# A change to a kernel

A Trainium2 kernel in raw Bass. Each change is traced through the code before it is run; then its result is given, and at the end why.

## The reference

~~~python
import numpy as np
import jax
import jax.numpy as jnp
def _softmax(x, axis=-1):
    return jax.nn.softmax(x, axis=axis)
def _gelu(x):
    return jax.nn.gelu(x, approximate=True)
def _silu(x):
    return jax.nn.silu(x)
def _sigmoid(x):
    return jax.nn.sigmoid(x)
def _layernorm(x, axis=-1, eps=1e-05):
    m = jnp.mean(x, axis=axis, keepdims=True)
    v = jnp.var(x, axis=axis, keepdims=True)
    return (x - m) / jnp.sqrt(v + eps)
def _scatter_add(tgt, idx, src, axis=0):
    return tgt.at[idx].add(src)
def _segment_sum(src, seg, n):
    return jax.ops.segment_sum(src, seg, n)
kernel_name = 'mk_adj_resnorm_d1_adj_r2_64b2d9'
def setup_inputs(seed: int=0):
    np.random.seed(seed)
    _w = jnp.asarray
    def _rec_inputs():
        import jax
        import jax.numpy as jnp
        _gk = jax.random.key(seed)
        x = -0.0002928 + 1 * jax.random.normal(jax.random.fold_in(_gk, 1), (8192, 256), jnp.float32)
        _a = jax.random.bernoulli(jax.random.fold_in(_gk, 2), 0.000244141, (8192, 8192))
        _a = jnp.logical_or(_a, jnp.eye(8192, dtype=bool))
        _af = _a.astype(jnp.float32)
        _af = _af * jax.random.uniform(jax.random.fold_in(_gk, 3), (8192, 8192), jnp.float32, 0.05, 1)
        adj = _af
        return (x, adj)
    x, adj = _rec_inputs()
    def _L0_gnn_setup():
        import jax, jax.numpy as jnp
        import numpy as np
        def _bin_sign(v):
            return jnp.sign(v)
        def _bin_sign_z(v):
            return jnp.maximum(jnp.sign(v), 0.0)
        key = jax.random.key(seed)
        k1, k2, k3 = jax.random.split(key, 3)
        N, D_IN, D_OUT = (4096, 256, 256)
        x = jax.random.normal(k1, (N, D_IN), dtype=jnp.float32)
        support = jax.random.uniform(k2, (N, N), dtype=jnp.float32)
        weight = jax.random.normal(k3, (D_OUT, D_IN), dtype=jnp.float32)
        return {'x': x, 'support': support, 'weight': weight}
    _L0_gnn_all = _L0_gnn_setup()
    _L0_gnn_in = {k: v for k, v in _L0_gnn_all.items() if k in ('weight',)}
    del _L0_gnn_all
    return {'x': x, 'adj': adj, 'L0_gnn_weight': _L0_gnn_in['weight']}
def reference(x, adj, L0_gnn_weight):
    import jax
    import jax.numpy as jnp
    def _L0_gnn_ref(x, support, weight):
        import jax, jax.numpy as jnp
        import numpy as np
        def _bin_sign(v):
            return jnp.sign(v)
        def _bin_sign_z(v):
            return jnp.maximum(jnp.sign(v), 0.0)
        bw = _bin_sign(weight)
        ba = _bin_sign_z(x)
        xw = ba @ bw.T
        out = support @ xw
        return jax.nn.relu(out)
    x = _layernorm(x + _L0_gnn_ref(x, adj, L0_gnn_weight), axis=-1)
    return x
_drawn_inputs = setup_inputs
def setup_inputs(seed=0):
    import zlib
    import numpy as np
    out = dict(_drawn_inputs(seed))
    spreads = {}
    factors = {}
    for name, (base, spread) in spreads.items():
        noise = np.random.default_rng([zlib.crc32(name.encode()), seed]).standard_normal(out[name].shape)
        drawn = base * np.exp(spread * noise) if base else spread * noise
        out[name] = jnp.asarray(drawn.astype(out[name].dtype))
    for name, factor in factors.items():
        out[name] = (out[name] * factor).astype(out[name].dtype)
    return out
~~~

## The kernel

This version passes the check below.

~~~python
import concourse.bass as bass
from concourse import mybir
from contextlib import ExitStack
P = 128
Q = 32
G = P // Q
BANK = 512
def build(nc, x, adj, w, out):
    f32, f32r, bf16 = mybir.dt.float32, mybir.dt.float32r, mybir.dt.bfloat16
    ALU = mybir.AluOpType
    ACT = mybir.ActivationFunctionType
    N, D = x.shape
    MB = BANK
    NT = MB // Q
    MT = MB // P
    NBLK = N // MB
    DH = D // P
    SLOTS = 4
    CH = 8
    KC = N // CH
    KG = KC // G
    KB = KG // Q
    NCHUNK = NBLK * CH
    UK = 2
    UE = UK * MB
    UPC = KB // UK
    UB = CH * UPC
    UNITS = NBLK * UB
    RING = 6
    V_UNITS = 10
    TP = 4
    EPS = 1e-5
    GK = 4
    GROUPS = CH * KB // GK
    UPG = GK // UK
    STEP_BUFS = 2
    EARLY_CASTS = 3
    C4 = D // G
    MEANS_AT, VARS_AT = 8, 16
    TAIL = 4
    HALF = MB // 2
    PIECES = [(NBLK - 1, range(0, MT // 2))] + [(NBLK + i, range(m, m + 1)) for i, m in enumerate(range(MT // 2, MT))]
    kinds = ["V" if n * V_UNITS % UB < V_UNITS else "P" for n in range(UB)] * NBLK
    kinds[1] = "V"
    kinds[UPC * 3:UPC * 3 + 2] = "VP"
    before = {k: [0] * (UNITS + 1) for k in "PV"}
    for n, kind in enumerate(kinds):
        for k in "PV":
            before[k][n + 1] = before[k][n] + (k == kind)
    assert "VV" not in "".join(kinds[1:]) and kinds[-1] == "P"
    def ordinal(n):
        return before[kinds[n]][n]
    HALVED = 3
    UPFRONT = 4
    X_PIECES = [(g * GK, GK) for g in range(HALVED * UPC // UPG)] + [(c * KB, KB) for c in range(HALVED, CH)]
    def piece_of_group(g):
        return [i for i, (first, count) in enumerate(X_PIECES) if first <= g * GK < first + count][0]
    def piece_of_chunk(c):
        return X_PIECES.index((c * KB, KB))
    adj_v = adj.rearrange("(b t i) (c g k) -> b c g i t k", t=NT, i=Q, c=CH, g=G)
    x_turn = x.rearrange("(c g b j) d -> c g j b d", c=CH, g=G, b=KB)
    x_quads = x.rearrange("(b t r) (q c) -> b q r t c", t=NT, r=Q, q=G)
    out_quads = out.rearrange("(b t r) (q c) -> b q r t c", t=NT, r=Q, q=G)
    x_rows = x.rearrange("(b m p) d -> b p m d", m=MT, p=P)
    out_rows = out.rearrange("(b m p) d -> b p m d", m=MT, p=P)
    w_rows = w.rearrange("(a p) i -> p a i", p=P)
    ctx = ExitStack()
    with ctx:
        def sb(name, shape, dt):
            return ctx.enter_context(nc.sbuf_tensor(name, shape, dt))
        def sem(name):
            return ctx.enter_context(nc.semaphore(name))
        with nc.sbuf_tensor("x_sb", [P, CH * KB, D], f32) as x_sb:
            pass
        xw = sb("xw", [P, CH * KB, D], f32r)
        raw = sb("raw", [P, SLOTS, NT * KG], f32)
        turned = sb("turned", [P, TP, UE], f32)
        hi = sb("hi", [P, RING, UE], f32r)
        lo = sb("lo", [P, RING, UE], f32r)
        rows = sb("rows", [P, MT, D], f32)
        rows_e = sb("rows_e", [P, NT, C4], f32)
        relu = sb("relu", [P, DH, MB], f32)
        ident = sb("ident", [P, P], f32)
        ident_b = sb("ident_b", [P, P], bf16)
        stats = sb("stats", [P, MT, 6], f32)
        mv = sb("mv", [P, MT, 2], f32)
        std = sb("std", [P, MT], f32)
        rstd = sb("rstd", [P, MT], f32)
        shift = sb("shift", [P, MT], f32)
        quad = sb("quad", [P, Q], f32)
        quads = sb("quads", [P, P], f32)
        stats_q = sb("stats_q", [P, NT, 6], f32)
        dev_q = sb("dev_q", [P, NT, 2], f32)
        sq_q = sb("sq_q", [P, NT, 2], f32)
        std_q = sb("std_q", [P, NT], f32)
        rstd_q = sb("rstd_q", [P, NT], f32)
        shift_q = sb("shift_q", [P, NT], f32)
        eps = sb("eps", [P, 1], f32)
        warm = sb("warm", [P, 1], f32)
        rows_q = [rows_e[:], rows[:].rearrange("p m d -> p (m d)").rearrange("p (t c) -> p t c", t=NT)]
        flat = [t.rearrange("p a b -> p (a b)") for t in (relu[:], rows[:])]
        cast_x = flat[0].bitcast(bf16).rearrange("p (s k d) -> p s k d", s=STEP_BUFS, k=GK)
        step_xT = flat[1].bitcast(bf16).rearrange("p (s k a n) -> p s k a n", s=2, k=GK, a=DH)
        w_sb, w_neg = (flat[1][:, i * DH * D:(i + 1) * DH * D].rearrange("p (a i) -> p a i", a=DH) for i in range(2))
        sign_w = rows_e[:].rearrange("p t c -> p (t c)").bitcast(bf16)[:, 0:DH * D].rearrange("p (a i) -> p a i", a=DH)
        sign_wT = sb("sign_wT", [P, DH, D], bf16)
        ps = ctx.enter_context(nc.psum_tensor("ps", [P, 8 * BANK], f32))
        acc = [[ps[:, (2 * h + a) * BANK:(2 * h + a + 1) * BANK] for a in range(DH)] for h in range(2)]
        pair = [ps[:, 2 * h * BANK:(2 * h + 2) * BANK].rearrange("p (a t r) -> p a t r", a=DH, t=NT) for h in range(2)]
        sum_means, sum_vars = (ps[:, b * BANK:b * BANK + NT] for b in (6, 7))
        back = ps[:, 6 * BANK:8 * BANK].rearrange("p (m d) -> p m d", m=MT)
        turned_v = ps[:, 4 * BANK:6 * BANK]
        tail = [[ps[:, b * BANK:b * BANK + HALF] for b in banks] for banks in ((0, 1), (4, 5))]
        ps_xw = ps[:, 2 * BANK:4 * BANK].rearrange("p (k d) -> p k d", k=GK)
        ps_xT = [ps[:, b * BANK:(b + 1) * BANK].bitcast(bf16).rearrange("p (k a n) -> p k a n", k=GK, a=DH)
                 for b in (6, 7)]
        ps_wT = ps[:, 4 * BANK:5 * BANK].bitcast(bf16)[:, 0:DH * D].rearrange("p (a d) -> p a d", a=DH)
        w_loaded = sem("w_loaded")
        x_loaded = [sem(f"x_loaded{i}") for i in range(len(X_PIECES))]
        halves_loaded = [sem(f"halves_loaded{i}") for i in range(2 * HALVED)]
        adj_loaded = [sem(f"adj_loaded{s}") for s in range(SLOTS)]
        quads_loaded = [sem(f"quads_loaded{i}") for i in range(2)]
        quads_stored = [sem(f"quads_stored{i}") for i in range(2)]
        rows_loaded = sem("rows_loaded")
        rows_stored = sem("rows_stored")
        zeroed = sem("zeroed")
        eps_set = sem("eps_set")
        idents_made = sem("idents_made")
        w_negs = sem("w_negs")
        signs_made = sem("signs_made")
        signs_turned = sem("signs_turned")
        signs_copied = sem("signs_copied")
        first_cast = sem("first_cast")
        pool_casts = sem("pool_casts")
        casts_made = sem("casts_made")
        casts_turned = sem("casts_turned")
        steps_made = sem("steps_made")
        xw_made = sem("xw_made")
        xw_copied = sem("xw_copied")
        units_turned = sem("units_turned")
        his_made = sem("his_made")
        p_los_made = sem("p_los_made")
        v_los_made = sem("v_los_made")
        units_used = sem("units_used")
        tail_sums = sem("tail_sums")
        mains_copied = sem("mains_copied")
        sums_joined = sem("sums_joined")
        sums_turned = sem("sums_turned")
        quad_made = sem("quad_made")
        quads_made = sem("quads_made")
        means_summed = sem("means_summed")
        devs_made = sem("devs_made")
        squares_made = sem("squares_made")
        parts_made = sem("parts_made")
        vars_summed = sem("vars_summed")
        relus_turned = sem("relus_turned")
        sums_made = sem("sums_made")
        stats_made = sem("stats_made")
        mvs_made = sem("mvs_made")
        stds_made = sem("stds_made")
        rstds_made = sem("rstds_made")
        shifts_made = sem("shifts_made")
        blocks_done = sem("blocks_done")
        tile_done = sem("tile_done")
        tile_stored = sem("tile_stored")
        last_piece_done = sem("last_piece_done")
        block = ctx.enter_context(nc.Block())
        LOWER, UPPER = range(0, G // 2), range(G // 2, G)
        def raw_view(ch):
            return raw[:, ch % SLOTS, :].rearrange("p (t k) -> p t k", t=NT)
        def start_chunk(eng, ch, quadrants):
            for g in quadrants:
                eng.dma_start(raw_view(ch)[g * Q:(g + 1) * Q],
                              adj_v[ch // CH, ch % CH, g]).then_inc(adj_loaded[ch % SLOTS], 16)
        def start_half(eng, i, quadrants):
            ch, t0 = i // 2, i % 2 * NT // 2
            for g in quadrants:
                eng.dma_start(raw_view(ch)[g * Q:(g + 1) * Q, t0:t0 + NT // 2],
                              adj_v[0, ch, g, :, t0:t0 + NT // 2]).then_inc(halves_loaded[i], 16)
        def start_x(eng, i, quadrants):
            first, count = X_PIECES[i]
            c, k = first // KB, first % KB
            for g in quadrants:
                eng.dma_start(x_sb[g * Q:(g + 1) * Q, first:first + count],
                              x_turn[c, g, :, k:k + count]).then_inc(x_loaded[i], 16)
        def issue_at(ch, half):
            if ch == 3:
                return 6 + half
            early = 4 + 2 * half if ch < CH else max(CH + 3 - ch, 0) + half
            return UPC * (ch - SLOTS + 1) + early
        def x_at(c, half):
            return {3: 4 + half, 4: 8}.get(c, UPC * c - 9)
        def start_upfront(eng, side):
            for i in range(1, UPFRONT):
                start_x(eng, i, side)
                if i < UPFRONT - 1:
                    start_half(eng, i, side)
        def start_rest_of_halved(eng, n, side):
            if n == 0:
                start_half(eng, 3, side)
            if n == 1:
                start_x(eng, 4, side)
            if n == 2:
                start_half(eng, 4, side)
            if n == 3:
                start_x(eng, 5, side)
                start_half(eng, 5, side[0:1])
            if n == 4:
                start_half(eng, 5, side[1:2])
        def load_quads(eng, b, side):
            if b >= 2:
                eng.wait_ge(quads_stored[b % 2], b // 2 * G * 16)
            elif b == 0:
                eng.wait_ge(signs_turned, 1)
            else:
                eng.wait_ge(xw_made, GROUPS)
            for q in side:
                eng.dma_start(rows_q[b % 2][q * Q:(q + 1) * Q], x_quads[b, q]).then_inc(quads_loaded[b % 2], 16)
        def store_quads(eng, b, side):
            eng.wait_ge(blocks_done, b + 1)
            for q in side:
                eng.dma_start(out_quads[b, q], rows_q[b % 2][q * Q:(q + 1) * Q]).then_inc(quads_stored[b % 2], 16)
        @block.sync
        def _(sp):
            sp.dma_start(w_sb[:, 0], w_rows[:, 0]).then_inc(w_loaded, 16)
            start_x(sp, 0, LOWER)
            start_half(sp, 0, LOWER)
            start_upfront(sp, LOWER)
            for n in range(UPC + 1):
                sp.wait_ge(units_turned, n + 1)
                start_rest_of_halved(sp, n, LOWER)
            def load_chunk(ch):
                if ch >= SLOTS:
                    sp.wait_ge(units_turned, (ch - SLOTS + 1) * UPC)
                start_chunk(sp, ch, LOWER)
            for c in range(HALVED, CH):
                for half in range(2):
                    sp.wait_ge(units_turned, x_at(c, half) + 1)
                    start_x(sp, piece_of_chunk(c), LOWER[half:half + 1])
                for half in range(2):
                    sp.wait_ge(units_turned, issue_at(c, half) + 1)
                    start_chunk(sp, c, LOWER[half:half + 1])
            for b in range(1, NBLK):
                for c in range(CH):
                    load_chunk(b * CH + c)
                    if c == 0:
                        load_quads(sp, b - 1, LOWER)
                    if c == 3 and b >= 2:
                        store_quads(sp, b - 2, LOWER)
            sp.wait_ge(quads_stored[1], (NBLK - 1) // 2 * G * 16)
            sp.dma_start(rows[:], x_rows[NBLK - 1]).then_inc(rows_loaded, 16)
            store_quads(sp, NBLK - 2, LOWER)
            for b, ms in PIECES[0], PIECES[2]:
                if b == NBLK - 1:
                    sp.wait_ge(blocks_done, NBLK)
                else:
                    sp.wait_ge(last_piece_done, 1)
                sp.dma_start(out_rows[NBLK - 1, :, ms[0]:ms[-1] + 1],
                             rows[:, ms[0]:ms[-1] + 1]).then_inc(rows_stored, 16)
            sp.wait_ge(rows_stored, 2 * 16)
            for i in range(2):
                sp.wait_ge(quads_stored[i], (NBLK - i) // 2 * G * 16)
            sp.wait_ge(tile_stored, 16)
        @block.gpsimd
        def _(pool):
            pool.memset(eps[:], EPS).then_inc(eps_set, 1)
            pool.memset(ident[:], 0.0).then_inc(zeroed, 1)
            pool.memset(ident_b[:], 0.0).then_inc(zeroed, 1)
            pool.wait_ge(zeroed, 2)
            for m in (ident, ident_b):
                pool.affine_select(out=m[:], in_=m[:], compare_op=ALU.not_equal, fill=1.0, base=0,
                                   pattern=[[-1, P]], channel_multiplier=1).then_inc(idents_made, 1)
            for g in range(1, EARLY_CASTS):
                pool.wait_ge(x_loaded[g], G * 16)
                if g >= STEP_BUFS:
                    pool.wait_ge(casts_turned, g - STEP_BUFS + 1)
                pool.tensor_copy(cast_x[:, g % STEP_BUFS], x_sb[:, g * GK:(g + 1) * GK]).then_inc(pool_casts, 1)
            for n in range(UNITS):
                if kinds[n] == "P":
                    pool.wait_ge(his_made, n + 1)
                    pool.tensor_tensor(lo[:, n % RING], turned[:, ordinal(n) % TP], hi[:, n % RING].bitcast(f32),
                                       ALU.subtract).then_inc(p_los_made, 1)
        @block.scalar
        def _(act):
            def cast(n):
                act.wait_ge(x_loaded[piece_of_group(n)], G * 16)
                act.wait_ge(casts_turned, n - STEP_BUFS + 1)
                act.activation(cast_x[:, n % STEP_BUFS], x_sb[:, n * GK:(n + 1) * GK],
                               ACT.Copy).then_inc(casts_made, 1)
            def copy_xw(n):
                act.wait_ge(xw_made, n + 1)
                act.activation(xw[:, n * GK:(n + 1) * GK], ps_xw, ACT.Copy).then_inc(xw_copied, 1)
            def make_hi(n):
                act.wait_ge(units_turned, n + 1)
                if n >= RING:
                    act.wait_ge(units_used, n - RING + 1)
                src = turned[:, ordinal(n) % TP] if kinds[n] == "P" else turned_v
                act.activation(hi[:, n % RING], src, ACT.Copy).then_inc(his_made, 1)
            def make_std(n, ms):
                act.wait_ge(mvs_made, n - NBLK + 2)
                act.activation(std[:, ms], mv[:, ms, 1], ACT.Sqrt, bias=eps[:]).then_inc(stds_made, 1)
            def normalise(n, m, last):
                act.wait_ge(shifts_made, n + 1)
                done = act.activation(rows[:, m], rows[:, m], ACT.Identity,
                                      bias=shift[:, m:m + 1], scale=rstd[:, m:m + 1])
                if last:
                    done.then_inc(blocks_done, 1)
            def ending(b, u):
                if u == 23:
                    act.wait_ge(vars_summed, b + 1)
                    act.activation(std_q[:], sum_vars, ACT.Sqrt, bias=eps[:], scale=1.0 / Q).then_inc(stds_made, 1)
                if 27 <= u < 31:
                    act.wait_ge(shifts_made, b + 1)
                    for t in range((u - 27) * G, (u - 26) * G):
                        row = rows_q[b % 2][:, t]
                        done = act.activation(row, row, ACT.Identity, bias=shift_q[:, t:t + 1], scale=rstd_q[:, t:t + 1])
                    if u == 30:
                        done.then_inc(blocks_done, 1)
                if u == 31:
                    store_quads(act, b, UPPER)
            act.dma_start(w_sb[:, 1], w_rows[:, 1]).then_inc(w_loaded, 16)
            start_x(act, 0, UPPER)
            start_half(act, 0, UPPER)
            act.wait_ge(eps_set, 1)
            act.activation(warm[:], eps[:], ACT.Copy)
            start_upfront(act, UPPER)
            for n in range(UNITS):
                make_hi(n)
                if n == UPC:
                    cast(EARLY_CASTS)
                if n < HALVED * UPC and n % UPC in ((0, UPG) if n < UPC else (0,)):
                    copy_xw(n // UPG)
                if UPC <= n < HALVED * UPC and n % UPC == UPC - 1:
                    copy_xw(n // UPG)
                start_rest_of_halved(act, n, UPPER)
                for c in range(HALVED, CH):
                    for half in range(2):
                        if n == x_at(c, half):
                            start_x(act, piece_of_chunk(c), UPPER[half:half + 1])
                for ch in range(HALVED, NCHUNK):
                    for half in range(2):
                        if n == issue_at(ch, half):
                            start_chunk(act, ch, UPPER[half:half + 1])
                if HALVED * UPC <= n < UB and n % UPG:
                    copy_xw(n // UPG)
                if n < UB and n % UPG and EARLY_CASTS < n // UPG + 2 < GROUPS:
                    cast(n // UPG + 2)
                if n % UB == 20 and n // UB < NBLK - 1:
                    load_quads(act, n // UB, UPPER)
                if n >= UB:
                    ending(n // UB - 1, n % UB)
            act.wait_ge(sums_made, NBLK - 1)
            act.wait_ge(units_used, UNITS - TAIL)
            for a in range(DH):
                act.activation(relu[:, a], acc[(NBLK - 1) % 2][a], ACT.Copy).then_inc(mains_copied, 1)
            n, ms = PIECES[0]
            make_std(n, slice(ms[0], ms[-1] + 1))
            for m in ms:
                normalise(n, m, m == ms[-1])
            for n, ms in PIECES[1:]:
                make_std(n, slice(ms[0], ms[-1] + 1))
            n, ms = PIECES[1]
            m = ms[0]
            act.wait_ge(shifts_made, n + 1)
            act.activation(rows[:, m], rows[:, m], ACT.Identity,
                           bias=shift[:, m:m + 1], scale=rstd[:, m:m + 1]).then_inc(tile_done, 1)
            act.wait_ge(tile_done, 1)
            act.dma_start(out_rows[NBLK - 1, :, m:m + 1], rows[:, m:m + 1]).then_inc(tile_stored, 16)
        @block.vector
        def _(dve):
            dve.wait_ge(w_loaded, DH * 16)
            dve.tensor_scalar(w_neg, w_sb, 0.0, None, ALU.is_lt).then_inc(w_negs, 1)
            dve.wait_ge(w_negs, 1)
            dve.scalar_tensor_tensor(out=sign_w, in0=w_sb, scalar=0.0, in1=w_neg,
                                     op0=ALU.is_gt, op1=ALU.subtract).then_inc(signs_made, 1)
            def make_step(n):
                dve.wait_ge(casts_turned, n + 1)
                if n >= 2:
                    dve.wait_ge(xw_made, n - 1)
                dve.tensor_scalar(step_xT[:, n % 2], ps_xT[n % 2], 0.0, None, ALU.is_gt).then_inc(steps_made, 1)
            def turn(n):
                ch, u = n // UPC, n % UPC
                if ch < HALVED:
                    if u < 2:
                        dve.wait_ge(halves_loaded[2 * ch + u], G * 16)
                elif u == 0:
                    dve.wait_ge(adj_loaded[ch % SLOTS], (ch // SLOTS + (ch % SLOTS >= HALVED)) * G * 16)
                if kinds[n] == "P":
                    dst = turned[:, ordinal(n) % TP]
                    if ordinal(n) >= TP:
                        dve.wait_ge(p_los_made, ordinal(n) - TP + 1)
                else:
                    dst = turned_v
                    if n == 0:
                        dve.wait_ge(signs_copied, 1)
                    else:
                        dve.wait_ge(v_los_made, ordinal(n))
                src = raw[:, ch % SLOTS, :].rearrange("p (t k j) -> p k t j", t=NT, j=Q)
                if ch < HALVED:
                    g, t0 = u // UPG, u % UPG * NT // 2
                    uk, src = GK, src[:, g * GK:(g + 1) * GK, t0:t0 + NT // 2]
                else:
                    uk, src = UK, src[:, u * UK:(u + 1) * UK]
                dve.transpose(dst.rearrange("p (k t j) -> p k t j", k=uk, j=Q), src).then_inc(units_turned, 1)
            def make_lo(n):
                dve.wait_ge(his_made, n + 1)
                dve.tensor_tensor(lo[:, n % RING], turned_v[:, :],
                                  hi[:, n % RING].bitcast(f32), ALU.subtract).then_inc(v_los_made, 1)
            def add_rows(ms):
                dve.tensor_tensor(rows[:, ms], back[:, ms], rows[:, ms], ALU.add).then_inc(sums_made, 1)
            def make_stats(n, m):
                dve.wait_ge(sums_made, n + 1)
                dve.bn_stats(stats[:, m], rows[:, m]).then_inc(stats_made, 1)
            def make_mv(m):
                return dve.bn_aggr(mv[:, m], stats[:, m])
            def make_rstd(n, ms):
                dve.wait_ge(stds_made, n + 1)
                dve.reciprocal(rstd[:, ms], std[:, ms]).then_inc(rstds_made, 1)
            def make_shift(n, ms):
                dve.wait_ge(rstds_made, n + 1)
                dve.scalar_tensor_tensor(out=shift[:, ms], in0=mv[:, ms, 0], scalar=-1.0, in1=rstd[:, ms],
                                         op0=ALU.mult, op1=ALU.mult).then_inc(shifts_made, 1)
            def ending(b, u):
                means, parts = stats_q[:, :, 1::3], stats_q[:, :, 2::3]
                back_q = flat[0].rearrange("p (t c) -> p t c", t=NT)
                if u == 7:
                    dve.wait_ge(units_used, (b + 1) * UB)
                    dve.wait_ge(sums_made, b)
                    dve.transpose(flat[0].rearrange("p (t a j) -> p a t j", t=NT, a=DH), pair[b % 2]).then_inc(sums_turned, 1)
                if u == 8:
                    dve.wait_ge(sums_turned, b + 1)
                    dve.wait_ge(quads_loaded[b % 2], (b // 2 + 1) * G * 16)
                    dve.scalar_tensor_tensor(out=rows_q[b % 2], in0=back_q, scalar=0.0, in1=rows_q[b % 2],
                                             op0=ALU.max, op1=ALU.add).then_inc(sums_made, 1)
                if 9 <= u < 13:
                    dve.wait_ge(sums_made, b + 1)
                    for t in range((u - 9) * G, (u - 8) * G):
                        dve.bn_stats(stats_q[:, t], rows_q[b % 2][:, t]).then_inc(stats_made, 1)
                if u == 16:
                    dve.wait_ge(means_summed, b + 1)
                    for e in range(2):
                        last = dve.tensor_tensor(dev_q[:, :, e], stats_q[:, :, 1 + 3 * e], sum_means, ALU.subtract)
                    last.then_inc(devs_made, 1)
                if u == 17:
                    dve.wait_ge(devs_made, b + 1)
                    dve.tensor_tensor(sq_q[:], dev_q[:], dev_q[:], ALU.mult).then_inc(squares_made, 1)
                if u == 18:
                    dve.wait_ge(squares_made, b + 1)
                    dve.scalar_tensor_tensor(out=dev_q[:], in0=sq_q[:], scalar=float(Q), in1=parts,
                                             op0=ALU.mult, op1=ALU.add).then_inc(parts_made, 1)
                if u == 25:
                    dve.wait_ge(stds_made, b + 1)
                    dve.reciprocal(rstd_q[:], std_q[:]).then_inc(rstds_made, 1)
                if u == 26:
                    dve.wait_ge(rstds_made, b + 1)
                    dve.scalar_tensor_tensor(out=shift_q[:], in0=sum_means, scalar=-1.0, in1=rstd_q[:],
                                             op0=ALU.mult, op1=ALU.mult).then_inc(shifts_made, 1)
            def make_quads():
                dve.wait_ge(idents_made, 2)
                dve.tensor_reduce(quad[:], ident[:].rearrange("p (q r) -> p r q", q=G), mybir.AxisListType.X,
                                  ALU.add).then_inc(quad_made, 1)
                dve.wait_ge(quad_made, 1)
                for q in range(G):
                    last = dve.tensor_scalar(quads[:, q * Q:(q + 1) * Q], quad[:], 1.0 / (G * 2), None, ALU.mult)
                last.then_inc(quads_made, 1)
            dve.wait_ge(x_loaded[0], G * 16)
            dve.tensor_copy(cast_x[:, 0], x_sb[:, 0:GK]).then_inc(first_cast, 1)
            dve.wait_ge(signs_turned, 1)
            for i in range(DH):
                last = dve.tensor_copy(sign_wT[:, i].rearrange("p (a q j) -> p a q j", a=DH, q=G),
                                       ps_wT[:, i].rearrange("p (q a j) -> p a q j", q=G, a=DH))
            last.then_inc(signs_copied, 1)
            make_step(0)
            turn(0)
            for n in range(1, UNITS):
                rows_later = n < HALVED * UPC and n % UPC == 1
                if rows_later and kinds[n - 1] == "V":
                    make_lo(n - 1)
                if n == 1:
                    make_step(1)
                turn(n)
                if kinds[n - 1] == "V" and not rows_later and not (n < UB and n % UPC == 0):
                    make_lo(n - 1)
                g = n // UPG
                if n < UB and n % UPG == 0 and g % 2 and g > 1:
                    make_step(g)
                if n < UB and n % UPC == UPC - 1:
                    if kinds[n] == "V":
                        make_lo(n)
                    if g + 1 < GROUPS:
                        make_step(g + 1)
                if n == UB - 2:
                    make_quads()
                if n >= UB:
                    ending(n // UB - 1, n % UB)
            dve.wait_ge(rows_loaded, 16)
            def count(n, ms):
                for m in ms:
                    make_stats(n, m)
                dve.wait_ge(stats_made, (NBLK - 1) * NT + ms[-1] + 1)
                for m in ms:
                    last = make_mv(m)
                last.then_inc(mvs_made, 1)
            def join(i, a):
                half = slice(i * HALF, (i + 1) * HALF)
                dve.wait_ge(mains_copied, a + 1)
                dve.wait_ge(tail_sums, i * DH + a + 1)
                dve.tensor_tensor(relu[:, a, half], tail[i][a], relu[:, a, half], ALU.add).then_inc(sums_joined, 1)
            def add_piece(n, ms):
                dve.wait_ge(relus_turned, (ms[-1] // 2 + 1) * 2)
                piece = slice(ms[0], ms[-1] + 1)
                dve.scalar_tensor_tensor(out=rows[:, piece], in0=back[:, piece], scalar=0.0, in1=rows[:, piece],
                                         op0=ALU.max, op1=ALU.add).then_inc(sums_made, 1)
                count(n, ms)
            join(0, 0)
            join(0, 1)
            n, ms = PIECES[0]
            add_piece(n, ms)
            join(1, 0)
            join(1, 1)
            make_rstd(n, slice(ms[0], ms[-1] + 1))
            make_shift(n, slice(ms[0], ms[-1] + 1))
            for n, ms in PIECES[1:]:
                add_piece(n, ms)
            n, ms = PIECES[1]
            make_rstd(n, slice(ms[0], ms[-1] + 1))
            make_shift(n, slice(ms[0], ms[-1] + 1))
            n, ms = PIECES[2]
            make_rstd(n, slice(ms[0], ms[-1] + 1))
            dve.wait_ge(rstds_made, n + 1)
            m = ms[0]
            dve.tensor_scalar(rows[:, m], rows[:, m], mv[:, m, 0:1], rstd[:, m:m + 1],
                              ALU.subtract, ALU.mult).then_inc(last_piece_done, 1)
        @block.tensor
        def _(pe):
            pe.wait_ge(idents_made, 2)
            pe.wait_ge(signs_made, 1)
            for a in range(DH):
                for i in range(DH):
                    last = pe.transpose(ps_wT[:, i, a * P:(a + 1) * P], sign_w[:, a, i * P:(i + 1) * P], ident_b[:])
            last.then_inc(signs_turned, 1)
            def turn_step(n):
                if n == 0:
                    pe.wait_ge(first_cast, 1)
                elif n < EARLY_CASTS:
                    pe.wait_ge(pool_casts, n)
                else:
                    pe.wait_ge(casts_made, n - EARLY_CASTS + 1)
                if n >= 2:
                    pe.wait_ge(steps_made, n - 1)
                for k in range(GK):
                    for i in range(DH):
                        last = pe.transpose(ps_xT[n % 2][:, k, i], cast_x[:, n % STEP_BUFS, k, i * P:(i + 1) * P],
                                            ident_b[:])
                last.then_inc(casts_turned, 1)
            def make_xw(n):
                pe.wait_ge(steps_made, n + 1)
                if n >= 1:
                    pe.wait_ge(xw_copied, n)
                for k in range(GK):
                    for i in range(DH):
                        last = pe.matmul(ps_xw[:, k], step_xT[:, n % 2, k, i], sign_wT[:, i],
                                         start=(i == 0), stop=(i == DH - 1))
                last.then_inc(xw_made, 1)
            def use_unit(n):
                b, u = n // UB, n % UB
                if b == 0 and u % UPG == 0:
                    pe.wait_ge(xw_copied, u // UPG + 1)
                if u == 0 and b >= 2:
                    pe.wait_ge(sums_turned, b - 1)
                pe.wait_ge(p_los_made if kinds[n] == "P" else v_los_made, ordinal(n) + 1)
                last_step = CH * KB - 1 - (TAIL * UK if b == NBLK - 1 else 0)
                def half_product(k, a, part):
                    step, n0 = u // UPG * GK + k, u % UPG * MB // 2
                    return pe.matmul(acc[b % 2][a][:, n0:n0 + MB // 2], xw[:, step, a * P:(a + 1) * P],
                                     part[:, n % RING, k * MB // 2:(k + 1) * MB // 2],
                                     start=(n == 0 and k == 0 and part is hi), stop=False)
                def product(k, a, part):
                    step = u * UK + k
                    return pe.matmul(acc[b % 2][a], xw[:, step, a * P:(a + 1) * P],
                                     part[:, n % RING, k * MB:(k + 1) * MB],
                                     start=(step == 0 and part is hi),
                                     stop=(step == last_step and part is lo))
                if n < HALVED * UPC:
                    for k in range(GK):
                        for a in range(DH):
                            for part in (hi, lo):
                                last = half_product(k, a, part)
                else:
                    for k in range(UK):
                        for a in range(DH):
                            for part in (hi, lo):
                                last = product(k, a, part)
                last.then_inc(units_used, 1)
            def use_tail():
                for i in range(2):
                    n0 = i * HALF
                    for n in range(UNITS - TAIL, UNITS):
                        if i == 0:
                            pe.wait_ge(p_los_made if kinds[n] == "P" else v_los_made, ordinal(n) + 1)
                        if i == 1 and n == UNITS - TAIL:
                            pe.wait_ge(v_los_made, ordinal(UNITS - 3) + 1)
                        def product(k, a, part):
                            step = n % UB * UK + k
                            return pe.matmul(tail[i][a], xw[:, step, a * P:(a + 1) * P],
                                             part[:, n % RING, k * MB + n0:k * MB + n0 + HALF],
                                             start=(n == UNITS - TAIL and k == 0 and part is hi),
                                             stop=(step == CH * KB - 1 and part is lo))
                        if n < UNITS - 1:
                            for k in range(UK):
                                for a in range(DH):
                                    for part in (hi, lo):
                                        product(k, a, part)
                        else:
                            for a in range(DH):
                                for k in range(UK):
                                    for part in (hi, lo):
                                        last = product(k, a, part)
                                last.then_inc(tail_sums, 1)
                        if i == 1 and n == UNITS - TAIL:
                            turn_piece(0)
                turn_piece(1)
            def turn_piece(i):
                for a in range(DH):
                    pe.wait_ge(sums_joined, i * DH + a + 1)
                    for m in range(i * MT // 2, (i + 1) * MT // 2):
                        last = pe.transpose(back[:, m].rearrange("p (q a j) -> p a q j", q=G, a=DH)[:, a],
                                            relu[:, a, m * P:(m + 1) * P], ident[:])
                        if a == DH - 1:
                            last.then_inc(relus_turned, 1)
            def add_means(b):
                if b == 0:
                    pe.wait_ge(quads_made, 1)
                pe.wait_ge(stats_made, (b + 1) * NT)
                if b:
                    pe.wait_ge(shifts_made, b)
                for e in range(2):
                    last = pe.matmul(sum_means, quads[:], stats_q[:, :, 1 + 3 * e], start=(e == 0), stop=(e == 1))
                last.then_inc(means_summed, 1)
            def add_vars(b):
                pe.wait_ge(parts_made, b + 1)
                if b:
                    pe.wait_ge(stds_made, b)
                for e in range(2):
                    last = pe.matmul(sum_vars, quads[:], dev_q[:, :, e], start=(e == 0), stop=(e == 1))
                last.then_inc(vars_summed, 1)
            turn_step(0)
            pe.wait_ge(signs_copied, 1)
            make_xw(0)
            turn_step(1)
            for n in range(UNITS - TAIL):
                use_unit(n)
                if n < UB and n % UPG == 0:
                    g = n // UPG
                    if g + 1 < GROUPS:
                        make_xw(g + 1)
                    if g + 2 < GROUPS:
                        turn_step(g + 2)
                if n >= UB and n % UB == MEANS_AT:
                    add_means(n // UB - 1)
                if n >= UB and n % UB == VARS_AT:
                    add_vars(n // UB - 1)
            pe.wait_ge(sums_turned, NBLK - 1)
            pe.wait_ge(shifts_made, NBLK - 1)
            use_tail()
_INS = ['x', 'adj', 'L0_gnn_weight']
_OUTS = [((8192, 256), 'float32')]
def kernel(**inputs):
    import numpy as _np
    import concourse.bacc as _bacc
    from concourse import mybir as _mybir
    from concourse.bass_utils import run_bass_kernel_spmd as _run
    nc = _bacc.Bacc("TRN2", target_bir_lowering=False, num_devices=1)
    arrays, args = {}, []
    for name in _INS:
        a = _np.ascontiguousarray(inputs[name])
        arrays[f"in_{name}_dram"] = a
        args.append(nc.dram_tensor(f"in_{name}_dram", a.shape, _mybir.dt.from_np(a.dtype), kind="ExternalInput").ap())
    for i, (shape, dtype) in enumerate(_OUTS):
        dt = _mybir.dt.from_np(_np.dtype(dtype))
        args.append(nc.dram_tensor(f"out_{i}_dram", shape, dt, kind="ExternalOutput").ap())
    build(nc, *args)
    r = _run(nc, [arrays], core_ids=[0])
    got = tuple(r.results[0][f"out_{i}_dram"] for i in range(len(_OUTS)))
    return got[0]
~~~

## The check

Each version is built for the chip and then run in the instruction-level simulator with its race detector on. The run must end, and the outputs must be finite and agree with the reference within bounds. A version can fail by a data race, a semaphore race, a deadlock, NaN or inf, wrong values, a read of memory that it has not written, or a refusal by the build. The simulator fills memory that was never written with NaN and refuses most reads of bytes that still belong to an earlier tile.

## Change 1, to the kernel above

~~~diff
--- before.py
+++ after.py
@@ -36,7 +36,6 @@
     STEP_BUFS = 2
     EARLY_CASTS = 3
     C4 = D // G
-    MEANS_AT, VARS_AT = 8, 16
     TAIL = 4
     HALF = MB // 2
     PIECES = [(NBLK - 1, range(0, MT // 2))] + [(NBLK + i, range(m, m + 1)) for i, m in enumerate(range(MT // 2, MT))]
@@ -87,16 +86,15 @@
         std = sb("std", [P, MT], f32)
         rstd = sb("rstd", [P, MT], f32)
         shift = sb("shift", [P, MT], f32)
-        quad = sb("quad", [P, Q], f32)
-        quads = sb("quads", [P, P], f32)
         stats_q = sb("stats_q", [P, NT, 6], f32)
-        dev_q = sb("dev_q", [P, NT, 2], f32)
-        sq_q = sb("sq_q", [P, NT, 2], f32)
-        std_q = sb("std_q", [P, NT], f32)
-        rstd_q = sb("rstd_q", [P, NT], f32)
-        shift_q = sb("shift_q", [P, NT], f32)
+        scale_q = sb("scale_q", [P, 2, NT], f32)
         eps = sb("eps", [P, 1], f32)
         warm = sb("warm", [P, 1], f32)
+        in0 = relu.rearrange("p a b -> p (a b)")[0:Q]
+        near = in0[:, 0:NT * G * 6].rearrange("p (t q s) -> p t q s", t=NT, q=G)
+        mv_q = in0[:, 384:384 + NT * 2].rearrange("p (t e) -> p t e", t=NT)
+        std_q, neg_q = in0[:, 416:416 + NT], in0[:, 432:432 + NT]
+        fin_q = in0[:, 448:448 + NT * 2].rearrange("p (e t) -> p e t", e=2)
         rows_q = [rows_e[:], rows[:].rearrange("p m d -> p (m d)").rearrange("p (t c) -> p t c", t=NT)]
         flat = [t.rearrange("p a b -> p (a b)") for t in (relu[:], rows[:])]
         cast_x = flat[0].bitcast(bf16).rearrange("p (s k d) -> p s k d", s=STEP_BUFS, k=GK)
@@ -107,7 +105,6 @@
         ps = ctx.enter_context(nc.psum_tensor("ps", [P, 8 * BANK], f32))
         acc = [[ps[:, (2 * h + a) * BANK:(2 * h + a + 1) * BANK] for a in range(DH)] for h in range(2)]
         pair = [ps[:, 2 * h * BANK:(2 * h + 2) * BANK].rearrange("p (a t r) -> p a t r", a=DH, t=NT) for h in range(2)]
-        sum_means, sum_vars = (ps[:, b * BANK:b * BANK + NT] for b in (6, 7))
         back = ps[:, 6 * BANK:8 * BANK].rearrange("p (m d) -> p m d", m=MT)
         turned_v = ps[:, 4 * BANK:6 * BANK]
         tail = [[ps[:, b * BANK:b * BANK + HALF] for b in banks] for banks in ((0, 1), (4, 5))]
@@ -146,13 +143,12 @@
         mains_copied = sem("mains_copied")
         sums_joined = sem("sums_joined")
         sums_turned = sem("sums_turned")
-        quad_made = sem("quad_made")
-        quads_made = sem("quads_made")
-        means_summed = sem("means_summed")
-        devs_made = sem("devs_made")
-        squares_made = sem("squares_made")
-        parts_made = sem("parts_made")
-        vars_summed = sem("vars_summed")
+        relus_made = sem("relus_made")
+        stats_near = sem("stats_near")
+        mvs_near = sem("mvs_near")
+        negs_made = sem("negs_made")
+        fins_made = sem("fins_made")
+        fins_spread = sem("fins_spread")
         relus_turned = sem("relus_turned")
         sums_made = sem("sums_made")
         stats_made = sem("stats_made")
@@ -207,18 +203,18 @@
                 start_half(eng, 5, side[0:1])
             if n == 4:
                 start_half(eng, 5, side[1:2])
-        def load_quads(eng, b, side):
+        def load_quads(eng, b):
             if b >= 2:
                 eng.wait_ge(quads_stored[b % 2], b // 2 * G * 16)
             elif b == 0:
                 eng.wait_ge(signs_turned, 1)
             else:
                 eng.wait_ge(xw_made, GROUPS)
-            for q in side:
+            for q in range(G):
                 eng.dma_start(rows_q[b % 2][q * Q:(q + 1) * Q], x_quads[b, q]).then_inc(quads_loaded[b % 2], 16)
-        def store_quads(eng, b, side):
+        def store_quads(eng, b):
             eng.wait_ge(blocks_done, b + 1)
-            for q in side:
+            for q in range(G):
                 eng.dma_start(out_quads[b, q], rows_q[b % 2][q * Q:(q + 1) * Q]).then_inc(quads_stored[b % 2], 16)
         @block.sync
         def _(sp):
@@ -244,12 +240,12 @@
                 for c in range(CH):
                     load_chunk(b * CH + c)
                     if c == 0:
-                        load_quads(sp, b - 1, LOWER)
+                        load_quads(sp, b - 1)
                     if c == 3 and b >= 2:
-                        store_quads(sp, b - 2, LOWER)
+                        store_quads(sp, b - 2)
             sp.wait_ge(quads_stored[1], (NBLK - 1) // 2 * G * 16)
             sp.dma_start(rows[:], x_rows[NBLK - 1]).then_inc(rows_loaded, 16)
-            store_quads(sp, NBLK - 2, LOWER)
+            store_quads(sp, NBLK - 2)
             for b, ms in PIECES[0], PIECES[2]:
                 if b == NBLK - 1:
                     sp.wait_ge(blocks_done, NBLK)
@@ -306,18 +302,30 @@
                 if last:
                     done.then_inc(blocks_done, 1)
             def ending(b, u):
-                if u == 23:
-                    act.wait_ge(vars_summed, b + 1)
-                    act.activation(std_q[:], sum_vars, ACT.Sqrt, bias=eps[:], scale=1.0 / Q).then_inc(stds_made, 1)
-                if 27 <= u < 31:
-                    act.wait_ge(shifts_made, b + 1)
-                    for t in range((u - 27) * G, (u - 26) * G):
+                if u == RING - 1:
+                    act.wait_ge(units_used, (b + 1) * UB)
+                    for a in range(DH):
+                        act.activation(acc[b % 2][a], acc[b % 2][a], ACT.Relu).then_inc(relus_made, 1)
+                if u == 19:
+                    act.wait_ge(stats_made, (b + 1) * NT)
+                    for q in range(G):
+                        act.activation(near[:, :, q], stats_q[q * Q:(q + 1) * Q], ACT.Copy).then_inc(stats_near, 1)
+                if u == 24:
+                    act.wait_ge(mvs_near, (b + 1) * NT)
+                    act.activation(std_q, mv_q[:, :, 1], ACT.Sqrt, bias=eps[0:Q]).then_inc(stds_made, 1)
+                    act.activation(neg_q, mv_q[:, :, 0], ACT.Copy, scale=-1.0).then_inc(negs_made, 1)
+                if u == 27:
+                    act.wait_ge(fins_made, b + 1)
+                    for q in range(G):
+                        act.activation(scale_q[q * Q:(q + 1) * Q], fin_q, ACT.Copy).then_inc(fins_spread, 1)
+                if u >= 28:
+                    act.wait_ge(fins_spread, (b + 1) * G)
+                    for t in range((u - 28) * G, (u - 27) * G):
                         row = rows_q[b % 2][:, t]
-                        done = act.activation(row, row, ACT.Identity, bias=shift_q[:, t:t + 1], scale=rstd_q[:, t:t + 1])
-                    if u == 30:
+                        done = act.activation(row, row, ACT.Identity, bias=scale_q[:, 1, t:t + 1],
+                                              scale=scale_q[:, 0, t:t + 1])
+                    if u == UB - 1:
                         done.then_inc(blocks_done, 1)
-                if u == 31:
-                    store_quads(act, b, UPPER)
             act.dma_start(w_sb[:, 1], w_rows[:, 1]).then_inc(w_loaded, 16)
             start_x(act, 0, UPPER)
             start_half(act, 0, UPPER)
@@ -345,8 +353,6 @@
                     copy_xw(n // UPG)
                 if n < UB and n % UPG and EARLY_CASTS < n // UPG + 2 < GROUPS:
                     cast(n // UPG + 2)
-                if n % UB == 20 and n // UB < NBLK - 1:
-                    load_quads(act, n // UB, UPPER)
                 if n >= UB:
                     ending(n // UB - 1, n % UB)
             act.wait_ge(sums_made, NBLK - 1)
@@ -421,48 +427,31 @@
                 dve.scalar_tensor_tensor(out=shift[:, ms], in0=mv[:, ms, 0], scalar=-1.0, in1=rstd[:, ms],
                                          op0=ALU.mult, op1=ALU.mult).then_inc(shifts_made, 1)
             def ending(b, u):
-                means, parts = stats_q[:, :, 1::3], stats_q[:, :, 2::3]
-                back_q = flat[0].rearrange("p (t c) -> p t c", t=NT)
                 if u == 7:
-                    dve.wait_ge(units_used, (b + 1) * UB)
-                    dve.wait_ge(sums_made, b)
+                    dve.wait_ge(relus_made, (b + 1) * DH)
+                    if b:
+                        dve.wait_ge(fins_spread, b * G)
                     dve.transpose(flat[0].rearrange("p (t a j) -> p a t j", t=NT, a=DH), pair[b % 2]).then_inc(sums_turned, 1)
-                if u == 8:
+                if u == 9:
                     dve.wait_ge(sums_turned, b + 1)
                     dve.wait_ge(quads_loaded[b % 2], (b // 2 + 1) * G * 16)
-                    dve.scalar_tensor_tensor(out=rows_q[b % 2], in0=back_q, scalar=0.0, in1=rows_q[b % 2],
-                                             op0=ALU.max, op1=ALU.add).then_inc(sums_made, 1)
-                if 9 <= u < 13:
+                    dve.tensor_tensor(rows_q[b % 2], flat[0].rearrange("p (t c) -> p t c", t=NT), rows_q[b % 2],
+                                      ALU.add).then_inc(sums_made, 1)
+                if 10 <= u < 18:
                     dve.wait_ge(sums_made, b + 1)
-                    for t in range((u - 9) * G, (u - 8) * G):
+                    for t in range((u - 10) * 2, (u - 9) * 2):
                         dve.bn_stats(stats_q[:, t], rows_q[b % 2][:, t]).then_inc(stats_made, 1)
-                if u == 16:
-                    dve.wait_ge(means_summed, b + 1)
-                    for e in range(2):
-                        last = dve.tensor_tensor(dev_q[:, :, e], stats_q[:, :, 1 + 3 * e], sum_means, ALU.subtract)
-                    last.then_inc(devs_made, 1)
-                if u == 17:
-                    dve.wait_ge(devs_made, b + 1)
-                    dve.tensor_tensor(sq_q[:], dev_q[:], dev_q[:], ALU.mult).then_inc(squares_made, 1)
-                if u == 18:
-                    dve.wait_ge(squares_made, b + 1)
-                    dve.scalar_tensor_tensor(out=dev_q[:], in0=sq_q[:], scalar=float(Q), in1=parts,
-                                             op0=ALU.mult, op1=ALU.add).then_inc(parts_made, 1)
+                if 20 <= u < 24:
+                    dve.wait_ge(stats_near, (b + 1) * G)
+                    for t in range((u - 20) * G, (u - 19) * G):
+                        dve.bn_aggr(mv_q[:, t], near[:, t].rearrange("p q s -> p (q s)")).then_inc(mvs_near, 1)
                 if u == 25:
                     dve.wait_ge(stds_made, b + 1)
-                    dve.reciprocal(rstd_q[:], std_q[:]).then_inc(rstds_made, 1)
+                    dve.reciprocal(fin_q[:, 0], std_q).then_inc(rstds_made, 1)
                 if u == 26:
                     dve.wait_ge(rstds_made, b + 1)
-                    dve.scalar_tensor_tensor(out=shift_q[:], in0=sum_means, scalar=-1.0, in1=rstd_q[:],
-                                             op0=ALU.mult, op1=ALU.mult).then_inc(shifts_made, 1)
-            def make_quads():
-                dve.wait_ge(idents_made, 2)
-                dve.tensor_reduce(quad[:], ident[:].rearrange("p (q r) -> p r q", q=G), mybir.AxisListType.X,
-                                  ALU.add).then_inc(quad_made, 1)
-                dve.wait_ge(quad_made, 1)
-                for q in range(G):
-                    last = dve.tensor_scalar(quads[:, q * Q:(q + 1) * Q], quad[:], 1.0 / (G * 2), None, ALU.mult)
-                last.then_inc(quads_made, 1)
+                    dve.wait_ge(negs_made, b + 1)
+                    dve.tensor_tensor(fin_q[:, 1], neg_q, fin_q[:, 0], ALU.mult).then_inc(fins_made, 1)
             dve.wait_ge(x_loaded[0], G * 16)
             dve.tensor_copy(cast_x[:, 0], x_sb[:, 0:GK]).then_inc(first_cast, 1)
             dve.wait_ge(signs_turned, 1)
@@ -489,8 +478,6 @@
                         make_lo(n)
                     if g + 1 < GROUPS:
                         make_step(g + 1)
-                if n == UB - 2:
-                    make_quads()
                 if n >= UB:
                     ending(n // UB - 1, n % UB)
             dve.wait_ge(rows_loaded, 16)
@@ -628,22 +615,6 @@
                                             relu[:, a, m * P:(m + 1) * P], ident[:])
                         if a == DH - 1:
                             last.then_inc(relus_turned, 1)
-            def add_means(b):
-                if b == 0:
-                    pe.wait_ge(quads_made, 1)
-                pe.wait_ge(stats_made, (b + 1) * NT)
-                if b:
-                    pe.wait_ge(shifts_made, b)
-                for e in range(2):
-                    last = pe.matmul(sum_means, quads[:], stats_q[:, :, 1 + 3 * e], start=(e == 0), stop=(e == 1))
-                last.then_inc(means_summed, 1)
-            def add_vars(b):
-                pe.wait_ge(parts_made, b + 1)
-                if b:
-                    pe.wait_ge(stds_made, b)
-                for e in range(2):
-                    last = pe.matmul(sum_vars, quads[:], dev_q[:, :, e], start=(e == 0), stop=(e == 1))
-                last.then_inc(vars_summed, 1)
             turn_step(0)
             pe.wait_ge(signs_copied, 1)
             make_xw(0)
@@ -656,12 +627,7 @@
                         make_xw(g + 1)
                     if g + 2 < GROUPS:
                         turn_step(g + 2)
-                if n >= UB and n % UB == MEANS_AT:
-                    add_means(n // UB - 1)
-                if n >= UB and n % UB == VARS_AT:
-                    add_vars(n // UB - 1)
             pe.wait_ge(sums_turned, NBLK - 1)
-            pe.wait_ge(shifts_made, NBLK - 1)
             use_tail()
 _INS = ['x', 'adj', 'L0_gnn_weight']
 _OUTS = [((8192, 256), 'float32')]
~~~

### Trace

1. The diff, in order.
   - Constants: `MEANS_AT, VARS_AT` go.
   - Buffers: `quad`, `quads`, `dev_q`, `sq_q`, `std_q`, `rstd_q` and `shift_q` go. `scale_q` [P, 2, NT] arrives. Views `near`, `mv_q`, `std_q`, `neg_q` and `fin_q` are cut from `relu`, partitions 0-31.
   - PSUM: `sum_means` and `sum_vars` (banks 6, 7) go.
   - Semaphores: seven go. `relus_made`, `stats_near`, `mvs_near`, `negs_made`, `fins_made` and `fins_spread` arrive.
   - DMA: `load_quads` and `store_quads` move wholly to sync, four DMAs each.
   - ScalarE `ending`: Relu at u=5, copies at 19, sqrt and negate at 24, spread at 27, normalise at 28-31.
   - VectorE `ending`: transpose at 7, add at 9, `bn_stats` at 10-17, `bn_aggr` at 20-23, reciprocal at 25, product at 26. `make_quads` goes.
   - TensorE: `add_means`, `add_vars` and the final wait on `shifts_made` go.

2. Sizes. N=8192 and D=256 give NBLK=16, NT=16, KC=1024, KG=256, KB=8, UPC=4, UB=32, UNITS=512. The flat `relu` has 1024 fp32 columns. `near` takes 0-383, `mv_q` 384-415, `std_q` 416-431, `neg_q` 432-447, `fin_q` 448-479. The views do not overlap.

3. Do the new operands fit their engines? The Relu reads and writes `acc` in PSUM as fp32, which the Trainium skill's PSUM page allows ScalarE. The copies between `stats_q[q*Q:(q+1)*Q]` and `near[:, :, q]` are [32,16,6] on both sides, with partition starts at multiples of 32. `fin_q` and each `scale_q` slice are [32,2,16]. The two-input VectorE product has both inputs at partition 0. `bn_aggr` gets 24 values, eight triples of (count, mean, spread), matching the layout the old code used with `1::3` and `2::3`. No operand fault appears.

4. Is the Relu on ScalarE ordered after TensorE? At u=5 of block b+1 it waits `units_used` >= (b+1)*32. For b=0 that is 32. `make_hi(37)` has just waited 37-6+1=32, so the wait adds no blockage. TensorE is in the other pair of banks. Its return in block b+2 waits `sums_turned` >= b+1, and that transpose waits `relus_made` >= (b+1)*2. The bank is handed on cleanly.

5. Can the transpose at u=7 overwrite live bytes of `flat[0]`? For b=0 the old contents are `cast_x`, read by TensorE before unit 31 is used. `relus_made` carries that order. For b>=1 it waits `fins_spread` >= 4b. That follows `fins_made`, hence the reciprocal, sqrt, negate, every `bn_aggr`, the `near` copies, the statistics and the add of block b-1. All earlier readers are covered, and so is the rewrite of `stats_q` at u=10.

6. Can `near` be written at u=19 while the add still reads `flat[0]`? The copies wait `stats_made` >= (b+1)*16. VectorE makes 8*2=16 per block, each group after `sums_made` >= b+1. So the add is finished. `bn_aggr` waits `stats_near` >= 4(b+1), the sqrt waits `mvs_near` >= 16(b+1), and the product waits both `rstds_made` and `negs_made`. The reads at 28-31 wait `fins_spread` >= 4(b+1). The bytes are always written first.

7. Does the exchange between ScalarE and VectorE lock up inside a block? The sequence is ACT 5, DVE 7, DVE 17, ACT 19, DVE 20-23, ACT 24, DVE 25-26, ACT 27. Each step waits on an earlier unit index of the other engine. `make_hi` and `turn` at those indices need nearby units within the rings, and `turn` at u=20 also its chunk's `adj_loaded`. The blocks pass.

8. Do the quad DMAs still balance? Sync issues `load_quads(b-1)` at block b, c=0, and `store_quads(b-2)` at c=3. For b=3, loading block 2 waits `quads_stored[0]` >= 64, supplied by `store_quads(0)` in block 2. For b=15 the store of block 13 precedes the wait `quads_stored[1]` >= 7*64=448: odd blocks 1 to 13 are seven stores of 64. At the end `quads_stored[0]` needs 512, from eight even blocks. At c=3, `blocks_done` >= b-1 is met when ScalarE passes n=32b-1, which does not need a later sync DMA. All totals agree.

9. Which shared counters did the removed lines feed? `sums_made`: 15 from `ending`, as before. `stats_made`: 15*16. `stds_made`: 15. `rstds_made`: 15. The removed line was `shift_q[:] ... .then_inc(shifts_made, 1)`, at u=26. Its replacement is `fin_q[:, 1], neg_q, fin_q[:, 0], ALU.mult).then_inc(fins_made, 1)`. So `shifts_made` stays at 0 through all 15 ended blocks.

10. Who still waits on `shifts_made`? TensorE's waits left with the diff. In the tail, `normalise` is unchanged: `act.wait_ge(shifts_made, n + 1)`, with `PIECES[0]` having n=NBLK-1=15, so it needs 16. The only increments left are in `make_shift`, called by VectorE for `PIECES[0]` and `PIECES[1]`. They bring the value to 1 and then 2. Before the change it was 15+1=16, and 17 for `PIECES[1]`.

11. Does anything else raise it? No other line increments `shifts_made`. VectorE can reach the first `make_shift`: `stds_made` is 15 and ScalarE's `make_std` makes it 16. ScalarE then stops at `shifts_made` >= 16. `make_std` for pieces 1 and 2 comes after that wait in its queue. VectorE therefore gets past `add_piece` and stops in `make_rstd` for n=16, needing `stds_made` >= 17 while it is 16. It never reaches its second `make_shift`, so the value ends at 1. `blocks_done` stays at 15, and sync waits for 16.

12. Tail buffers, briefly. ScalarE's copies into `relu` at the end follow its own `fins_spread` >= 60 wait. Banks 6 and 7 (`back`) no longer carry sums, so the dropped TensorE wait exposes nothing there. TensorE still waits `sums_turned` >= 15 before banks 0 and 1.

13. Forecast. The reuse of `relu` from one block to the next is closed by `fins_spread`, and no earlier race or refusal was found. The missing `shifts_made` counts are met on every schedule: ScalarE waits for 16 and the semaphore reaches 1. The run should stop in the final block with ScalarE, VectorE and sync all waiting.

Verdict before the run: it deadlocks (chance of passing: 2 in 100).

### Result

The version deadlocked.

~~~text
DeadlockException: Deadlock detected!
simulate(): machine quiescent with 14 timeline(s) still parked — deadlock:
  Core 0: ACT waits for DVE, DVE waits for ACT.
  Core 0: ACT is stuck at I-3798 (Activation, kernel.py:300): shifts_made (Sem163) is 1 and must be >= 16. DVE I-6204 (TensorScalarPtr, kernel.py:427) would add 1, but comes 1 instruction after I-6202, where DVE is stuck. What has yet to be added would bring it only to 2.
  Core 0: DVE is stuck at I-6202 (Reciproc
~~~

## Trying a fix

Steps 9 to 11 already found it. The message's `shifts_made` at 1, needing 16 and reaching only 2, is ACT at `normalise`; DVE stuck at the Reciprocal, one instruction before the second addition, is `make_rstd` for n=16. The `PIECES[1]` wait for 17 has the same stale base and needs 2.

~~~diff
--- before.py
+++ after.py
@@ -297,5 +297,5 @@
                 act.activation(std[:, ms], mv[:, ms, 1], ACT.Sqrt, bias=eps[:]).then_inc(stds_made, 1)
             def normalise(n, m, last):
-                act.wait_ge(shifts_made, n + 1)
+                act.wait_ge(shifts_made, n - NBLK + 2)
                 done = act.activation(rows[:, m], rows[:, m], ACT.Identity,
                                       bias=shift[:, m:m + 1], scale=rstd[:, m:m + 1])
@@ -368,5 +368,5 @@
             n, ms = PIECES[1]
             m = ms[0]
-            act.wait_ge(shifts_made, n + 1)
+            act.wait_ge(shifts_made, n - NBLK + 2)
             act.activation(rows[:, m], rows[:, m], ACT.Identity,
                            bias=shift[:, m:m + 1], scale=rstd[:, m:m + 1]).then_inc(tile_done, 1)
~~~

The two waits become 1 and 2, exactly what `make_shift` supplies for n=15 and n=16. The second addition follows `stds_made` >= 17, which ScalarE gives only after its first wait, so no count is ambiguous. The other tail totals still include their 15 blocks. The remaining risk is a fault in the new statistics path, such as wrong values, that the stop kept from being compared; the hand-overs there look closed. Chance of passing: 89 in 100.

The patched version passed the check.

The run confirms that waits of 1 and 2 let the tail finish with agreeing values; it was not run on a chip, and neither hunk was tested alone. The patch cures the fault, adds no order and gives up nothing of the change. "The other tail totals still include their 15 blocks" is too wide: `mvs_made` is raised only in the tail, by `count`. Another place: let the product at u=26 raise `shifts_made`, with ScalarE's u=27 wait on it.

## Why change 1 failed

The deciding rule is that a wait needs as many increments as it names, counted over every phase that raises the semaphore. It comes from the code and the message. Before the change, the 15 increments from `ending` were part of what both tail waits counted. A chip would hang too, by the code: the Trainium skill's page on debugging hangs names unsatisfiable semaphore waits as a cause. Not run there.

The trace in hindsight. The forecast was right, and by the real cause. Step 9 decided it by listing which shared counters the removed lines had fed; step 10 found the waits left behind, and step 11 followed them to the stop. The message confirms the value of `shifts_made` and both stuck engines. Steps 9, 10 and 11 hold.

The patched version's pass settles for the simulator the doubts of steps 3 to 8 and 12, on operands, reuse of `relu`, banks and DMA counts, since the patch alters only the two waits.

To carry over. When a change takes increments away from a semaphore, for example by giving a replaced producer a new one, list every remaining wait on the old semaphore, in later phases too. Then recompute each threshold without the removed increments, or let another instruction in the right place supply them.
